# A change to a kernel

A Trainium2 kernel in Tile for eight cores. Each change is traced through the code before it is run; then its result is given, and at the end why.

## The inputs

From the reference program:

~~~python
kernel_name = 'mk_perceiver_d1_seqx_r4_7af662'
~~~

The reference program's inputs, by name, type and shape, before any split over the cores:

~~~text
x: bfloat16 [64, 32, 256]
ctx_1024: bfloat16 [64, 257, 256]
L0_xattn_Wq: bfloat16 [256, 256]
L0_xattn_bq: bfloat16 [256]
L0_xattn_Wk: bfloat16 [256, 256]
L0_xattn_bk: bfloat16 [256]
L0_xattn_Wv: bfloat16 [256, 256]
L0_xattn_bv: bfloat16 [256]
L0_xattn_Wo: bfloat16 [256, 256]
L0_xattn_bo: bfloat16 [256]
L0_attn_ln1_w: bfloat16 [256]
L0_attn_ln2_w: bfloat16 [256]
L0_attn_time_decay: bfloat16 [256]
L0_attn_time_first: bfloat16 [256]
L0_attn_time_mix_k: bfloat16 [256]
L0_attn_time_mix_v: bfloat16 [256]
L0_attn_time_mix_r: bfloat16 [256]
L0_attn_W_key: bfloat16 [256, 256]
L0_attn_W_value: bfloat16 [256, 256]
L0_attn_W_recept: bfloat16 [256, 256]
L0_attn_W_out: bfloat16 [256, 256]
L0_attn_time_mix_k2: bfloat16 [256]
L0_attn_time_mix_r2: bfloat16 [256]
L0_attn_W_key2: bfloat16 [256, 1024]
L0_attn_W_value2: bfloat16 [1024, 256]
L0_attn_W_recept2: bfloat16 [256, 256]
L0_ffn_w_gate: bfloat16 [8, 256]
L0_ffn_W1: bfloat16 [8, 256, 1024]
L0_ffn_b1: bfloat16 [8, 1024]
L0_ffn_W2: bfloat16 [8, 1024, 256]
L0_ffn_b2: bfloat16 [8, 256]
~~~

## The kernel

This version passes the check below. Parts that the changes do not touch are left out, as marked.

~~~python
import contextlib
from concourse import bass, mybir
from concourse.masks import make_identity
from concourse.kernels.custom_comms.operand import get_peer_info
from concourse.libnrt import PhysicalAddress, logical_to_physical_core_id
F32 = mybir.dt.float32
BF = mybir.dt.bfloat16
I32 = mybir.dt.int32
U32 = mybir.dt.uint32
ALU = mybir.AluOpType
ACT = mybir.ActivationFunctionType
AX = mybir.AxisListType
WAIT = {"v": 1000, "s": 1000, "pe": 1000}
CORES = ("core_a", "core_b", "hbm")
NB, T, C = 8, 32, 256
NK = 257
NE, HID = 8, 1024
CAP = 128
E20 = 485165195.40979
EM20 = 2.061153622438558e-09
A_ = "L0_attn_"
class VT:
    def __init__(self, rec, shape, alloc, psum, prev):
        self.rec, self.shape, self.alloc, self.psum, self.prev = rec, list(shape), alloc, psum, prev
        self.real, self.acc = None, []
    def __getitem__(self, idx):
        return VAP(self, idx, [])
    def get(self):
        if self.real is None:
            self.real = self.alloc()
        return self.real
class VAP:
    def __init__(self, vt, idx, chain, tok=None, scale=1.0):
        self.vt, self.idx, self.chain, self.tok, self.scale = vt, idx, chain, tok, scale
    def region(self):
        idx = self.idx if isinstance(self.idx, tuple) else (self.idx,)
        out = []
        for d, n in enumerate(self.vt.shape):
            i = idx[d] if d < len(idx) else slice(None)
            if isinstance(i, slice):
                lo, hi, st = i.indices(n)
                out.append((lo, hi, st))
            else:
                out.append((i, i + 1, 1))
        return out
    @property
    def shape(self):
        idx = self.idx if isinstance(self.idx, tuple) else (self.idx,)
        ints = [d for d, i in enumerate(idx) if not isinstance(i, slice)]
        return [-(-(hi - lo) // st) for d, (lo, hi, st) in enumerate(self.region()) if d not in ints]
    def size(self):
        n = 1
        for lo, hi, st in self.region()[1:]:
            n *= max(1, -(-(hi - lo) // st))
        return n * self.scale
    def _add(self, name, a, k):
        return VAP(self.vt, self.idx, self.chain + [(name, a, k)], self.tok, self.scale)
    def __getitem__(self, idx):
        return self._add("__getitem__", (idx,), {})
    def rearrange(self, *a, **k):
        return self._add("rearrange", a, k)
    def unsqueeze(self, *a, **k):
        return self._add("unsqueeze", a, k)
    def to_broadcast(self, *a, **k):
        return self._add("to_broadcast", a, k)
    def dyn(self, reg, tok):
        r = self._add("shape_from_register", (reg,), {})
        r.tok, r.scale = tok, 0.5
        return r
    def get(self):
        ap = self.vt.get()[self.idx]
        for name, a, k in self.chain:
            ap = getattr(ap, name)(*a, **k)
        return ap
class Op:
    __slots__ = ("i", "eng", "fn", "dur", "lat", "deps", "succ", "prio", "npred", "est", "dma", "start", "cols", "bonus", "alt", "fill")
class Recorder:
    def __init__(self, tc, engines):
        self.tc, self.ops, self.engines, self.lastdma, self.filler, self.rate = tc, [], engines, None, None, 1.05
        self.grp, self.gscale, self.bonus = None, 1.0, 0
    def proxy(self, name):
        return Proxy(self, name)
    @contextlib.contextmanager
    def group(self, scale=1.0):
        self.grp, self.gscale = [], scale
        yield
        self.grp = None
    def add(self, eng, fn, reads, writes, dur, lat, dma=0, after=(), alt=None):
        if self.grp:
            o = self.grp[0]
            o.fn.append(fn)
            o.dur += dur * self.gscale
        else:
            o = Op()
            o.i, o.eng, o.fn, o.dur, o.lat, o.dma, o.cols = len(self.ops), eng, [fn], dur, lat, dma, 0
            o.deps, o.succ, o.fill, o.bonus, o.alt = {}, [], None, self.bonus, alt
            if self.grp is not None:
                o.dur *= self.gscale
                self.grp.append(o)
            self.ops.append(o)
        for a in after:
            o.deps[a.i] = 0
        for ap, wr in [(a, False) for a in reads] + [(a, True) for a in writes]:
            vt, reg = ap.vt, ap.region()
            if vt.prev is not None:
                for p, _, _ in vt.prev.acc:
                    if p is not o:
                        o.deps[p.i] = max(o.deps.get(p.i, 0), 1)
            for p, pr, pw in vt.acc:
                if p is o:
                    continue
                over = all(a0 < b1 and b0 < a1 for (a0, a1, _), (b0, b1, _) in zip(reg, pr))
                if wr or pw or (vt.psum and (p.eng != eng)):
                    if over or vt.psum:
                        o.deps[p.i] = max(o.deps.get(p.i, 0), 2 if over and pw else 1)
            vt.acc.append((o, reg, wr))
            if ap.tok is not None:
                o.deps[ap.tok.i] = 1
        return o
    def lag(self, p, o):
        if p.eng == o.eng and not p.dma:
            return {"v": 125, "s": 150}.get(p.eng, 0) if o.deps.get(p.i) == 2 else 0
        return p.lat
    def schedule(self):
# ... lines 125 to 133 left out
        def enable(o):
            ready[o.eng].append(o)
            if o.alt:
                ready[o.alt[0]].append(o)
# ... lines 138 to 142 left out
        while len(order) - nfill < len(ops):
# ... lines 144 to 149 left out
            t, e = best
            if e == "pe" and not self.filler:
                if t > free["pe"]:
                    free["pe"], t = t, t + 93
            elif e == "pe" and t > 700:
                gap = t - max(free["pe"], 700)
                k = max(0, int((gap - 40) / 67))
# ... lines 157 to 166 left out
            if e in WAIT:
                for c in ready[e]:
                    if t < c.est and c.prio > o.prio + WAIT[e] and t + o.dur - c.est > c.est - t:
                        o = c
                if o.est > t:
                    free[e] = o.est
                    continue
            ready[o.eng].remove(o)
            if o.alt:
                ready[o.alt[0]].remove(o)
                if o.alt[0] == e:
                    o.eng, o.fn, o.dur, o.lat = o.alt
            if o.fill is not None:
                self.filler, cols = o.fill, max(cols, self.rate * max(t - 700, 0))
# ... lines 181 to 196 left out
    def keep_warm(self, fn):
        o = Op()
        o.i, o.eng, o.fn, o.start, o.dur, o.prio = -1, "pe", [fn], 0, 67, 0
        return o
    def emit(self):
        last = {}
        for o in self.schedule():
            for fn in o.fn:
                if o.eng in last:
                    with self.tc.issue_after(last[o.eng].ins):
                        r = fn()
                else:
                    r = fn()
                if r is not None:
                    last[o.eng] = r
        return last
class Either:
    def __init__(self, rec):
        self.rec = rec
    def __call__(self, out, a):
        rec, n, ps = self.rec, out.size(), a.vt.psum
        v, s = rec.engines["v"], rec.engines["s"]
        per = (1.04 if ps else 0.52) if a.vt.f32 or out.vt.f32 else (0.52 if ps else 0.26)
        alt = ("s", [lambda: s.copy(out.get(), a.get())], 50 + 0.836 * n + (0 if ps else 43), 160)
        return rec.add("v", lambda: v.tensor_copy(out.get(), a.get()), [a], [out], 66 + n * per, 150, alt=alt)
def res(a):
    if isinstance(a, VAP):
        return a.get()
    if isinstance(a, (list, tuple)):
        return type(a)(res(x) for x in a)
    return a
class Proxy:
    def __init__(self, rec, name):
        self.rec, self.name, self.eng = rec, name, rec.engines[name]
    def __getattr__(self, m):
        def call(*a, **k):
            aps = [x for x in a if isinstance(x, VAP)]
            writes = [k["out"]] if "out" in k and isinstance(k["out"], VAP) else aps[:1] if "out" not in k else []
            if "accum_out" in k:
                writes.append(k["accum_out"])
            reads = [x for x in aps if not any(x is w for w in writes)]
            reads += [v for kk, v in k.items() if isinstance(v, VAP) and kk not in ("out", "accum_out")]
            after, dma = (), 0
            e = self.name
            part = m in ("matmul", "tensor_scalar") or m == "tensor_tensor" and e == "g"
            n = max([x.size() for x in writes] + ([x.size() for x in reads[:1]] if not part else []) + [1])
            f32 = any(x.vt.f32 for x in reads[:1 if m == "tensor_scalar" else None] + writes)
# ... lines 244 to 249 left out
            elif e == "pe":
                four = m == "matmul" and reads[0].vt.f32
                dur, lat = max(27, n * 0.53 * (4 if four else 1)), 200
            elif e == "s":
                dur, lat = 50 + 0.836 * n + (0 if any(x.vt.psum for x in reads) else 43) + (93 if isinstance(k.get("bias"), VAP) else 0), 160
            elif e == "v":
# ... lines 256 to 260 left out
                dur, lat = 66 + n * per, 150
                dur += 60 * sum(x.size() <= 2 and x.vt.f32 for x in reads[1:])
                if "scan" in m:
                    dur = 66 + 2.08 * n
                if m == "memset":
                    dur = 60 + n / 4
            else:
                f32 = any(x.vt.f32 for x in writes)
                per = {"memset": 0.88, "tensor_copy": 0.88, "tensor_tensor": 2.1 if f32 else 1.67, "tensor_scalar": 3.6, "affine_select": 0.9}.get(m, 1.0)
                dur, lat = 100 + per * n, 160
            rec, eng = self.rec, self.eng
            def fn():
                return getattr(eng, m)(*[res(x) for x in a], **{kk: res(v) for kk, v in k.items()})
            o = rec.add(e, fn, reads, writes, dur, lat, dma, after)
            if e == "pe":
                lo, hi, _ = reads[0].region()[0]
                o.cols += n * (hi - lo) / 128
            if e == "sy" and dma:
                rec.lastdma = o
            return o
# ... lines 281 to 306 left out
def input_shard_spec():
    return {"x": (CORES, None, None), "ctx_1024": (CORES, None, None)}
def kernel(tc, ins, outs):
    nc = tc.nc
    engines = {"v": nc.vector, "s": nc.scalar, "g": nc.gpsimd, "pe": nc.tensor, "sy": nc.sync}
    rec = Recorder(tc, engines)
    V, S, G, PE, SY = [rec.proxy(e) for e in ("v", "s", "g", "pe", "sy")]
# ... lines 314 to 317 left out
    with contextlib.ExitStack() as es:
# ... lines 319 to 322 left out
        def vtile(pool, shape, dt, tag, bufs, psum):
            hist = slots.setdefault(tag, [])
            k = len(hist)
            prev = hist[k - bufs] if k >= bufs else None
            t = VT(rec, shape, lambda: pool.tile(shape, dt, tag=f"{tag}.{k % bufs}", bufs=1, name=f"{tag}_{k % bufs}"), psum, prev)
            t.f32 = dt == F32
            hist.append(t)
            return t
        hold = []
        def ptile(shape, tag, dt=F32):
            h = slots.get("ps_S", [])
            if tag == "S" and hold and len(h) % 4 == hold[0][0]:
                h.append(hold[0][1])
            return vtile(ps, shape, dt, "ps_" + tag, {"pj": 2, "S": 4, "pv": 1, "tr": 1}[tag], True)
        def pj(shape, dt=F32):
            return ptile(shape, "pj", dt)
        def ct(shape, dt, name, tag=None):
            return vtile(cst, shape, dt, "c_" + (tag or name), 1, False)
        def wt(shape, dt, name, bufs=2, tag=None):
            tag = tag or name
            wbufs.setdefault(tag, bufs)
            return vtile(wk, shape, dt, "w_" + tag, wbufs[tag], False)
        wbufs = {}
        x_sb = ct([128, 2, C], BF, "x_sb")
# ... lines 347 to 355 left out
        def cTb(b):
            b0, t = [x for x in cTs if x[0] <= b][-1]
            return t, (b - b0) * NK
        def wload(eng, name, tag):
            t = wt([128, 2, C], BF, name + "_ld", 2, tag)
            eng.dma_start(out=t[:], in_=ins[name][:, :].rearrange("(o p) c -> p o c", p=128))
            return t
        Wk_ld = wload(S, "L0_xattn_Wk", "den")
# ... lines 364 to 366 left out
        S.dma_start(out=bqrow[:], in_=ins["L0_xattn_bq"][:].rearrange("(c p) -> c p", p=128))
# ... lines 368 to 371 left out
        def spare():
            t = ptile([128, 128], "S")
            return t, rec.keep_warm(lambda: nc.tensor.matmul(t.get()[:], zero[:], zero[:], start=True, stop=True))
        spare0, rec.filler = spare()
        ident = ct([128, 128], BF, "ident")
        rec.add("g", lambda: make_identity(nc, ident[:].get()), [], [ident[:]], 620, 160)
        identf = ct([128, 128], F32, "identf")
        G.tensor_copy(identf[:], ident[:])
        mask4 = ct([128, 2, 4], F32, "mask4")
        V.memset(mask4[:], 0.25)
# ... lines 382 to 416 left out
        def rload(n, t=None, **kw):
            k, m = ins[n].shape
            if t is None:
                t = ct([128, k // 128, m], BF, n + "_sb", **kw)
            SY.dma_start(out=t[:], in_=ins[n][:, :].rearrange("(c p) m -> p c m", p=128))
            wr[n] = t
# ... lines 423 to 427 left out
        for i, n in enumerate(vnB):
            G.dma_start(out=vrB[2 * i:2 * i + 2, :], in_=ins[n][:].rearrange("(c p) -> c p", p=128))
        rload(A_ + "W_key2", tag="W1last")
        rload(A_ + "W_recept2", small[:, 3, :, :])
        gaterow = ct([NE, C], BF, "gaterow")
# ... lines 433 to 439 left out
        def load_half(i):
            e, w = halves[i]
            if w == 0:
                t = ct([128, 2, HID], BF, f"W1_{e}", tag="W1last" if e == NE - 1 else f"W1_{e}")
                SY.dma_start(out=t[:], in_=ins["L0_ffn_W1"][e, :, :].rearrange("(c p) m -> p c m", p=128))
                W1s[e] = t
            else:
                t = ct([128, 8, C], BF, f"W2_{e}")
                SY.dma_start(out=t[:], in_=ins["L0_ffn_W2"][e, :, :].rearrange("(c p) m -> p c m", p=128))
                W2s[e] = t
        def wT(ld, eng, name, tag):
            t = ct([128, 2, 256], BF, name + "_T")
            tp = ptile([128, 2, 256], tag, BF)
            for c in range(2):
                for o in range(2):
                    PE.transpose(tp[:, c, o * 128:(o + 1) * 128], ld[:, o, c * 128:(c + 1) * 128], ident[:])
            eng(t[:], tp[:])
            return t
        cen = ct([128, 2, C], BF, "cen")
        G.memset(cen[:], -1.0 / C)
        for c in range(2):
            G.tensor_tensor(cen[:, c, c * 128:(c + 1) * 128], ident[:], cen[:, c, c * 128:(c + 1) * 128], ALU.add)
        P_ = {"cen": cen}
        xmv = [ct([128, 2], F32, f"xmv{n}") for n in range(2)]
# ... lines 464 to 467 left out
        tp = ptile([128, 2], "tr", BF)
        PE.transpose(tp[:], bqrow[:], ident[0:2, 0:2])
        bqT = ct([128, 2], F32, "bqT")
        V.tensor_copy(bqT[:], tp[:])
# ... lines 472 to 474 left out
        def prep_sel():
            V.tensor_reduce(jm[:], ident[:].rearrange("p (j q) -> p j q", j=4), AX.X, ALU.add)
            sf = ct([128, 32], F32, "self")
            V.tensor_reduce(sf[:], ident[:].rearrange("p (j q) -> p q j", j=4), AX.X, ALU.add)
            V.tensor_copy(qsel[:], sf[:])
        def prep_x():
            tp = ptile([128, 2, 2, 128], "pv", BF)
            with rec.group():
                for n in range(2):
                    for c in range(2):
                        PE.transpose(tp[:, n, c, :], x_sb[:, n, c * 128:(c + 1) * 128], ident[:])
            copy(xT[:], tp[:])
        def query(n):
# ... lines 488 to 493 left out
            for c in range(2):
                PE.transpose(tp[:, c, :], xn[n][:, c * 128:(c + 1) * 128], ident[:])
            xnT = wt([128, 2, 128], BF, "xnT", 2, "O")
            copy(xnT[:], tp[:])
            qps = ptile([128, 2, 128], "S" if n == 0 else "tr")
# ... lines 499 to 501 left out
            QT = wt([128, 2, 128], BF, "QT", 2, "OT")
# ... lines 503 to 515 left out
        VL = [ct([128, 16, 17], BF, f"VL{n}") for n in range(2)]
        def last_keys(bs):
            nb, n, k0 = len(bs), bs[0] // 4, bs[0] % 4
            klp = ptile([128, 2, nb], "pv")
            for k, bt in enumerate(bs):
                t, o = cTb(bt)
                if k and cTb(bt - 1)[0] is t:
                    continue
                w = sum(cTb(x)[0] is t for x in bs)
# ... lines 525 to 540 left out
        def last_cols(n):
            for b4 in range(4):
                t, o = cTb(4 * n + b4)
                G.tensor_copy(clxs[n][:, :, b4, :], t[:, :, o + NK - 1:o + NK].to_broadcast([128, 2, 32]))
            G.tensor_copy(VL[n][:, :, 16], hsel[:].rearrange("p a g j -> p (a g j)"))
        def last_values(n):
            clx = clxs[n]
            vlp = ptile([128, C], "pv")
            for c in range(2):
                PE.matmul(vlp[:], clx[:, c, :, :].rearrange("p b r -> p (b r)"), WvT[:, c, :], start=c == 0, stop=c == 1)
            vlb = wt([128, C], BF, "vlb")
            copy(vlb[:], vlp[:])
            G.tensor_tensor(VL[n][:, :, 0:16], vlb[:].rearrange("p (h d) -> p h d", d=16),
                            VL[n][:, :, 16:17].to_broadcast([128, 16, 16]), ALU.mult)
        nmall = [ct([128, 4, 4], F32, f"nmall{n}") for n in range(2)]
        def attn_batch(b):
            n, b4 = b // 4, b % 4
            KT = wt([128, 2, 256], BF, "KT")
            ctx, c0 = cTb(b)
            kp = pj([128, 2, 256])
            with rec.group():
                for h in range(2):
                    for c in range(2):
                        PE.matmul(kp[:, h, :], WkT[:, c, h * 128:(h + 1) * 128],
                                  ctx[:, c, c0:c0 + 256], start=c == 0, stop=c == 1)
            copy(KT[:], kp[:])
            sp = [ptile([128, 2, 256], "S") for g in range(2)]
            with rec.group(0.55):
# ... lines 569 to 572 left out
            if b == 0:
                rec.ops[-1].fill = False
            if b == NB - 1:
                t, filler = spare()
# ... lines 577 to 579 left out
            P = wt([128, 4, 256], BF, "P", 3)
# ... lines 581 to 587 left out
            PT = wt([128, 8, 128], BF, "PT", 8)
# ... lines 589 to 600 left out
        def pe_transpose(b, PT):
            tp = ptile([128, 8, 128], "pj" if b == 6 else "S", BF)
            for i in range(8):
                PE.transpose(tp[:, i, :], Ps[b][:, i // 2, i % 2 * 128:(i % 2 + 1) * 128], ident[:])
            copy(PT[:], tp[:])
        plTs = [None, None]
        def last_probs(n):
            pl = wt([128, 4, 4], F32, "pl")
            V.tensor_tensor(pl[:], nmall[n][:], SLn[n][:], ALU.subtract)
            S.activation(plz[n][:, :, 0:4], pl[:], ACT.Exp)
            tp = ptile([128, 128], "tr" if n == 0 else "S", BF)
            PE.transpose(tp[:], plz[n][:].rearrange("p b r -> p (b r)"), ident[:])
            plT = wt([128, 128], BF, "plT")
            copy(plT[:], tp[:])
            plTs[n] = plT
        pvs = [None, None]
        def pv_batch(b, PT):
            n, b4 = b // 4, b % 4
            pv = pvs[n]
            with rec.group():
                for h in range(16):
                    hh, g, j = h // 8, (h // 4) % 2, h % 4
                    i = 2 * g + hh
                    for k in range(2):
                        PE.matmul(pv[32 * b4:32 * b4 + 32, h, :], PT[:, 2 * i + k, j * 32:j * 32 + 32],
                                  Vb[b][:, k, h, :], start=h + k == 0, stop=False)
        qsel = ct([128, 32], BF, "qsel")
        jm = ct([128, 4], F32, "jm")
        def pv_batch2(b, PT, tag):
# ... lines 630 to 632 left out
            with rec.group():
                for h in range(0, 16, 4):
                    i = 2 * (h // 4 % 2) + h // 8
                    for k in range(2):
                        PE.matmul(pv[:, h:h + 4, :], PT[:, 2 * i + k, :], Vb[b][:, k, h:h + 4, :], start=h + k == 0, stop=False)
            PE.matmul(pv[:], plTs[n][r, :], VL[n][r, :, :], start=False, stop=True)
            rcp = wt([128, 4], F32, "rec4", 4)
            V.reciprocal(rcp[:], pv[:, 0:16:4, 16])
            rm = wt([128, 4, 4], F32, "rm", 4)
            V.tensor_tensor(rm[:], rcp[:].unsqueeze(2).to_broadcast([128, 4, 4]), jm[:].unsqueeze(1).to_broadcast([128, 4, 4]), ALU.mult)
            O = wt([128, C], BF, "Om", 2, "y" if b4 < 2 else "x3")
# ... lines 644 to 646 left out
        def attn_out(n):
            plT = plTs[n]
            pv = pvs[n]
            with rec.group(0.4):
                for j in range(4):
                    for b4 in range(4):
                        r = slice(32 * b4, 32 * b4 + 32)
                        PE.matmul(pv[r, j:16:4, :], plT[r, j * 32:j * 32 + 32], VL[n][r, j:16:4, :], start=False, stop=j == 3)
            rcp = wt([128, 16], F32, "rec")
            V.reciprocal(rcp[:], pv[:, :, 16])
            O = wt([128, C], BF, "O")
# ... lines 658 to 662 left out
        for n in range(2):
            hTs.append(ct([128, 2, 4, 33], BF, f"hT{n}"))
            h2Ts.append(ct([128, 2, 4, 33], BF, f"h2T{n}"))
            Xs.append(ct([128, 2, 2, 4, 33], F32, f"X{n}"))
        def prep_small():
            mean = ct([128, 128], BF, "mean")
            G.memset(mean[:], 1.0 / C)
            P_["mean"] = mean
            for t in hTs + h2Ts:
                G.memset(t[:, :, :, 0:1], 0.0)
            for t in Xs:
                G.memset(t[:, :, :, :, 0:1].rearrange("p a c b o -> p (a c b) o"), 0.0)
        def prep_vec():
            vA = ct([128, len(vnA), 2], F32, "vA")
            tp = ptile([128, 2 * len(vnA)], "tr", BF)
            PE.transpose(tp[:], vrA[:], ident[0:2 * len(vnA), 0:2 * len(vnA)])
            V.tensor_copy(vA[:].rearrange("p a b -> p (a b)"), tp[:])
            fac = ct([128, 5, 2, 2], F32, "fac")
# ... lines 681 to 687 left out
        def mixw(wname, i):
            w, fac = wr[A_ + wname], P_["fac"]
            m = w.shape[2]
            r = ct([128, 2, 2, m], BF, wname + "_mx")
            for c in range(2):
                for s in range(2):
                    if i < 3:
                        G.tensor_tensor(r[:, c, s, :], w[:, c, :], fac[:, i, s, c:c + 1].to_broadcast([128, m]), ALU.mult)
                    else:
                        V.tensor_scalar(r[:, c, s, :], w[:, c, :], fac[:, i, s, c:c + 1], None, ALU.mult)
            P_[wname] = r
        def prep_vec2():
            vB = ct([128, len(vnB), 2], F32, "vB")
            tp = ptile([128, 2 * len(vnB)], "pv", BF)
            PE.transpose(tp[:], vrB[:], ident[0:2 * len(vnB), 0:2 * len(vnB)])
            V.tensor_copy(vB[:].rearrange("p a b -> p (a b)"), tp[:])
            P_["u"] = vB[:, 3, :]
# ... lines 705 to 720 left out
        def prep_wo():
# ... lines 722 to 732 left out
            with rec.group():
                for c in range(2):
                    PE.matmul(tp[:], P_["vBb"][:, 0, c:c + 1], WocT[:, c, :], start=c == 0, stop=False)
                    PE.matmul(tp[:], P_["vBb"][:, 1, c:c + 1], cen[:, c, :], start=False, stop=c == 1)
            copy(crow[0:1, :], tp[:])
            P_["crow"] = crow
        def prep_wo2():
            WoT = P_["WoT"] = wT(Wo_ld, copy, "Wo", "S")
            orow = ct([128, C], BF, "orow")
            G.memset(orow[:], 0.0)
            tp = ptile([1, C], "S")
            with rec.group():
                for c in range(2):
                    PE.matmul(tp[:], P_["vBb"][:, 0, c:c + 1], WoT[:, c, :], start=c == 0, stop=False)
                for c in range(2):
                    PE.matmul(tp[:, c * 128:(c + 1) * 128], P_["vBb"][:, 1, c:c + 1], ident[:], start=False, stop=c == 1)
            copy(orow[0:1, :], tp[:])
            P_["orow"] = orow
        cwb = ct([128, 2, NE], BF, "cwb")
        cwrow = ct([NE, 2, 128], BF, "cwrow")
        cwall = ct([128, 2, NE], F32, "cwall")
        xbt = ct([128, 2, C], BF, "xbt")
        Ab = ct([128, 2, NE], BF, "Ab")
        rk = ct([128, 2, NE], F32, "rk")
        yts = [ct([128, 2, 128], BF, f"yt{k}") for k in range(2)]
        def prep_b():
            iot32 = ct([128, 128], I32, "iot32")
            G.iota(iot32[:], pattern=[[1, 128]], base=1, channel_multiplier=0)
            iotb = ct([128, 128], BF, "iotb")
            G.tensor_copy(iotb[:], iot32[:])
            iot8 = ct([128, NE], F32, "iot8")
            G.tensor_scalar(iot8[:], iot32[:, 0:NE], -1.0, None, ALU.add)
            tri = ct([128, 128], BF, "tri")
            G.memset(tri[:], 1.0)
            G.affine_select(out=tri[:], in_=tri[:], compare_op=ALU.is_gt, fill=0.0, base=0,
                            pattern=[[1, 128]], channel_multiplier=-1)
            onec = ct([128, 1], BF, "onec")
            G.memset(onec[:], 1.0)
            for t in yts:
                G.memset(t[:], 0.0)
            P_.update(iotb=iotb, iot8=iot8, tri=tri, onec=onec)
        def prep_b2():
            tp = ptile([128, 2, 8], "S", BF)
            for c in range(2):
                PE.transpose(tp[:, c, :], gaterow[:, c * 128:(c + 1) * 128], ident[0:8, 0:8])
            gT = ct([128, 2, 8], BF, "gT")
            V.tensor_copy(gT[:], tp[:])
            P_["gT"] = gT
            tp = ptile([128, 64], "S", BF)
            PE.transpose(tp[:], b1row[:], ident[0:64, 0:64])
            b1T = ct([128, 64], F32, "b1T")
            V.tensor_copy(b1T[:], tp[:])
            P_["b1T"] = b1T
        OTs, Us = [None, None], [None, None]
        def rstd(var, e, name):
            r = wt([128, 128], F32, name, 4, "rs")
            S.activation(r[:], var, ACT.Ln, bias=eps[:, e:e + 1])
            S.activation(r[:], r[:], ACT.Exp, scale=-0.5)
            return r
        def bc2(r):
            return r[:].unsqueeze(1).to_broadcast([128, 2, 128])
        xr = [ct([128, C], F32, f"xr{n}") for n in range(2)]
        def residual(n):
            at = ptile([128, C], "pv" if n == 0 else "pj")
            with rec.group():
                for c in range(2):
                    PE.matmul(at[:], OTs[n][:, c, :], P_["WoT"][:, c, :], start=c == 0, stop=False)
                PE.matmul(at[:], P_["ones"][:], P_["orow"][:], start=False, stop=False)
                for c in range(2):
                    PE.matmul(at[:, c * 128:(c + 1) * 128], Us[n][:, c, :], identf[:], start=False, stop=c == 1)
            V.tensor_tensor(xr[n][:], at[:], x_sb[:, n, :], ALU.add)
        def chain(n, O):
            a = (lambda sh, dt=F32: ptile(sh, "pv", dt)) if n == 0 else (lambda sh, dt=F32: ptile(sh, "pj", dt))
            b = (lambda sh, dt=F32: ptile(sh, "tr", dt)) if n == 0 else (lambda sh, dt=F32: ptile(sh, "S", dt))
            mean, u_ = P_["mean"], P_["u"]
            hT, h2T, X = hTs[n], h2Ts[n], Xs[n]
            r4 = lambda t: t.rearrange("p c (b t) -> p c b t", t=32)
            b4 = lambda t: t[:].rearrange("p (b t) -> p b t", t=32).unsqueeze(1).to_broadcast([128, 2, 4, 32])
            def meansq(src, name):
                sq = wt([128, 2, 128], BF, "sq", 3)
                S.activation(sq[:], src, ACT.Square)
                var = b([128, 128])
                with rec.group():
                    for c in range(2):
                        PE.matmul(var[:], mean[:], sq[:, c, :], start=c == 0, stop=c == 1)
                return var
            OT = wt([128, 2, 128], BF, "OT")
            OTs[n] = OT
            if n == 0:
                tp = b([128, 2, 128], BF)
                for c in range(2):
                    PE.transpose(tp[:, c, :], O[:, c * 128:(c + 1) * 128], ident[:])
            else:
                tp = b([128, 2, 128])
                for b4_ in range(4):
                    with rec.group():
                        for c in range(2):
                            PE.matmul(tp[:, c, 32 * b4_:32 * b4_ + 32], O[b4_][:, c * 128:(c + 1) * 128], qsel[:], start=True, stop=True)
            copy(OT[:], tp[:])
            x1 = a([128, 2, 128])
            with rec.group():
                for o in range(2):
                    for c in range(2):
                        PE.matmul(x1[:, o, :], P_["cen"][:, c, o * 128:(o + 1) * 128], xT[:, n, c, :], start=o + c == 0, stop=False)
                    PE.matmul(x1[:, o, :], P_["crow"][:, o * 128:(o + 1) * 128], P_["ones"][:], start=False, stop=False)
            with rec.group():
                for o in range(2):
                    for c in range(2):
                        PE.matmul(x1[:, o, :], P_["WocT"][:, c, o * 128:(o + 1) * 128], OT[:, c, :], start=False, stop=o + c == 2)
            var = meansq(x1[:], "1")
            rs = rstd(var[:], 1, "rs1")
            V.tensor_tensor(hT[:, :, :, 1:33], r4(x1[:]), b4(rs), ALU.mult)
            rx = rstd(var[:], 0, "rsx")
            x1s = wt([128, 2, 128], F32, "x1s")
            copy(x1s[:], x1[:])
            xnl = wt([128, 2, 128], F32, "xnl")
            G.tensor_tensor(xnl[:], x1s[:], bc2(rx), ALU.mult)
            def mixmm(dst, W, m, h):
                k = 0
                for c in range(2):
                    for s in range(2):
                        PE.matmul(dst, W[:, c, s, m * 128:(m + 1) * 128], h[:, c, :, 1 - s:33 - s], start=k == 0, stop=k == 3)
                        k += 1
            kps = a([128, 2, 128])
            with rec.group():
                for m in range(2):
                    mixmm(kps[:, m, :], P_["W_key"], m, hT)
            vps = b([128, 2, 128])
            with rec.group():
                for m in range(2):
                    mixmm(vps[:, m, :], P_["W_value"], m, hT)
            rr = a([128, 2, 128])
            with rec.group():
                for m in range(2):
                    mixmm(rr[:, m, :], P_["W_recept"], m, hT)
            if n == 0:
                prep_wo2()
                prep_b2()
            E = wt([128, 2, 2, 128], F32, "E")
            S.activation(E[:, 0, :, :], kps[:], ACT.Exp)
            for c in range(2):
                S.activation(E[:, 1, c, :], kps[:, c, :], ACT.Exp, bias=u_[:, c:c + 1])
            vs = wt([128, 2, 128], F32, "vs")
            copy(vs[:], vps[:])
            sg = wt([128, 2, 128], F32, "sg")
            S.activation(sg[:], rr[:], ACT.Exp, scale=-1.0)
            V.tensor_scalar(X[:, 1, :, :, 1:33], r4(E[:, 0, :, :]), E20, EM20, ALU.min, ALU.max)
            V.tensor_scalar(E[:, 1, :, :], E[:, 1, :, :], E20, EM20, ALU.min, ALU.max)
            Sc = wt([128, 2, 2, 4, 33], F32, "Sc")
            D0 = P_["D0"]
            fl = lambda t: t.rearrange("p c b t -> p (c b t)")
            V.tensor_tensor_scan(fl(Sc[:, 1]), fl(D0[:, 1]), fl(X[:, 1]), 0.0, ALU.mult, ALU.add)
            den = wt([128, 2, 128], F32, "den")
            V.scalar_tensor_tensor(r4(den[:]), Sc[:, 1, :, :, 0:32], 1e-8, r4(E[:, 1, :, :]), ALU.add, ALU.add)
            G.tensor_tensor(X[:, 0, :, :, 1:33], X[:, 1, :, :, 1:33], r4(vs[:]), ALU.mult)
            V.tensor_tensor_scan(fl(Sc[:, 0]), fl(D0[:, 0]), fl(X[:, 0]), 0.0, ALU.mult, ALU.add)
            V.tensor_scalar(sg[:], sg[:], 2.0 ** 60, 1.0, ALU.min, ALU.add)
            ev = wt([128, 2, 128], F32, "ev")
            G.tensor_tensor(ev[:], E[:, 1, :, :], vs[:], ALU.mult)
            V.tensor_tensor(den[:], den[:], sg[:], ALU.mult)
            S.activation(den[:], den[:], ACT.Ln)
            S.activation(den[:], den[:], ACT.Exp, scale=-1.0)
            num = wt([128, 2, 128], F32, "num")
            V.tensor_tensor(r4(num[:]), Sc[:, 0, :, :, 0:32], r4(ev[:]), ALU.add)
            y = wt([128, 2, 128], BF, "y")
            V.tensor_tensor(y[:], num[:], den[:], ALU.mult)
            x2 = a([128, 2, 128])
            with rec.group():
                for o in range(2):
                    PE.matmul(x2[:, o, :], identf[:], xnl[:, o, :], start=o == 0, stop=False)
            with rec.group():
                for o in range(2):
                    for c in range(2):
                        PE.matmul(x2[:, o, :], wr[A_ + "W_out"][:, c, o * 128:(o + 1) * 128], y[:, c, :], start=False, stop=o + c == 2)
            var2 = meansq(x2[:], "2")
            rs2 = rstd(var2[:], 2, "rs2")
            V.tensor_tensor(h2T[:, :, :, 1:33], r4(x2[:]), b4(rs2), ALU.mult)
            x2s = wt([128, 2, 128], F32, "x2s", 2, "num")
            copy(x2s[:], x2[:])
            xx = wt([128, 2, 128], F32, "xx", 2, "vs")
            G.tensor_tensor(xx[:], x1s[:], x2s[:], ALU.add)
            k2 = wt([128, 8, 128], BF, "k2", 2, "E")
            for u in range(4):
                kp = (a if u % 2 == 0 and n == 0 else b)([128, 2, 128])
                with rec.group():
                    for q in range(2):
                        mixmm(kp[:, q, :], P_["W_key2"], 2 * u + q, h2T)
                rl = wt([128, 2, 128], BF, "rl")
                S.activation(rl[:], kp[:], ACT.Relu)
                V.tensor_tensor(k2[:, 2 * u:2 * u + 2, :], rl[:], rl[:], ALU.mult)
            zp = b([128, 2, 128])
            with rec.group():
                for m in range(2):
                    mixmm(zp[:, m, :], P_["W_recept2"], m, h2T)
            z = wt([128, 2, 128], F32, "z", 2, "sg")
            S.activation(z[:], zp[:], ACT.Exp, scale=-1.0)
            V.tensor_scalar(z[:], z[:], 2.0 ** 60, None, ALU.min)
            S.activation(z[:], z[:], ACT.Ln, bias=1.0)
            S.activation(z[:], z[:], ACT.Exp, scale=-1.0)
            v2 = a([128, 2, 128])
            for o in range(2):
              with rec.group():
                for ht in range(8):
                    PE.matmul(v2[:, o, :], wr[A_ + "W_value2"][:, ht, o * 128:(o + 1) * 128], k2[:, ht, :], start=ht == 0, stop=ht == 7)
            ch = wt([128, 2, 128], F32, "ch", 2, "ev")
            V.tensor_tensor(ch[:], v2[:], z[:], ALU.mult)
            x3 = wt([128, 2, 128], BF, "x3")
            V.tensor_tensor(x3[:], ch[:], xx[:], ALU.add)
            U = wt([128, 2, 128], F32, "U")
            G.tensor_tensor(U[:], ch[:], x2s[:], ALU.add)
            Us[n] = U
            if n == 1:
                residual(n)
            xc = a([128, 2, 128])
            with rec.group():
                for o in range(2):
                    for c in range(2):
                        PE.matmul(xc[:, o, :], P_["cen"][:, c, o * 128:(o + 1) * 128], x3[:, c, :], start=c == 0, stop=c == 1)
            var3 = meansq(xc[:], "3")
            rs3 = rstd(var3[:], 0, "rs3")
            xbT = wt([128, 2, 128], BF, "xbT")
            V.tensor_tensor(xbT[:], xc[:], bc2(rs3), ALU.mult)
            lp = a([128, NE])
            with rec.group():
                for c in range(2):
                    PE.matmul(lp[:], xbT[:, c, :], P_["gT"][:, c, :], start=c == 0, stop=c == 1)
            tp = b([128, 2, 128], BF)
            with rec.group():
                for c in range(2):
                    PE.transpose(tp[:, c, :], xbT[:, c, :], ident[:])
            S.copy(xbt[:, n, :], tp[:].rearrange("p c t -> p (c t)"))
            lg = wt([128, NE], F32, "lg")
            V.tensor_copy(lg[:], lp[:])
            top = wt([128, 8], F32, "top")
            V.max(top[:], lg[:])
            ix = wt([128, 8], U32, "ix")
            V.max_index(ix[:], top[:], lg[:])
            ixf = wt([128, 2], F32, "ixf")
            V.tensor_copy(ixf[:], ix[:, 0:2])
            sel = wt([128, NE], F32, "sel")
            V.tensor_scalar(sel[:], P_["iot8"][:], ixf[:, 0:1], None, ALU.is_equal)
            V.scalar_tensor_tensor(Ab[:, n, :], P_["iot8"][:], ixf[:, 1:2], sel[:], ALU.is_equal, ALU.add)
            rp = b([128, NE])
            with rec.group():
                if n:
                    PE.matmul(rp[:], P_["ones"][:], Ab[:, 0, :], start=True, stop=False)
                PE.matmul(rp[:], P_["tri"][:], Ab[:, n, :], start=n == 0, stop=True)
            V.scalar_tensor_tensor(rk[:, n, :], rp[:], 1.0, Ab[:, n, :], ALU.add, ALU.mult)
            nt = wt([128, 1], F32, "nt")
            V.tensor_scalar(nt[:], top[:, 0:1], -1.0, None, ALU.mult)
            ex = wt([128, NE], F32, "ex")
            esum = wt([128, 1], F32, "esum")
            S.activation(ex[:], lg[:], ACT.Exp, bias=nt[:], accum_out=esum[:])
            exs.append(ex)
            V.reciprocal(esum[:], esum[:])
            V.scalar_tensor_tensor(cwall[:, n, :], ex[:], esum[:], Ab[:, n, :], ALU.mult, ALU.mult)
            V.tensor_copy(cwb[:, n, :], cwall[:, n, :])
            if n == 0:
                residual(n)
        pts = []
        prep_small()
# ... lines 994 to 997 left out
        for b in range(NB):
# ... lines 999 to 1010 left out
            if b == 2:
                prep_wo()
                last_values(0)
                mixw("W_key2", 3)
                mixw("W_recept2", 4)
            if b == 3:
                last_probs(0)
                last_values(1)
                for n in ("W_out", "W_value2"):
                    rload(A_ + n)
            if b == 4:
                prep_b()
            if b == 5:
                pvs[0] = ptile([128, 16, 17], "pv")
                for k in range(4):
                    pv_batch(k, pts[k])
                O0 = attn_out(0)
            if b == 7:
                last_probs(1)
                pe_transpose(6, pts[6])
                pe_transpose(7, pts[7])
                O1 = [pv_batch2(k, pts[k], "pv" if k < 6 else "pj") for k in range(4, 8)]
        for i in range(2 * NE):
            load_half(i)
        chain(0, O0)
        chain(1, O1)
        table = rec.add("s", lambda: nc.scalar.preload_act_table_set("gelu_and_others"), [t[:] for t in exs], [], 1283, 0)
        cp = ptile([1, NE], "tr")
        with rec.group():
            for n in range(2):
                PE.matmul(cp[:], P_["onec"][:], Ab[:, n, :], start=n == 0, stop=n == 1)
        ci = ct([1, NE], I32, "ci")
        V.tensor_scalar(ci[:], cp[:], 1.0, float(CAP), ALU.max, ALU.min)
        cm = ct([1, 1], F32, "cm")
        V.tensor_reduce(cm[:], cp[:], AX.X, ALU.max)
        cmi = ct([1, 1], I32, "cmi")
        V.tensor_copy(cmi[:], cm[:])
        toks = {}
        def shapes(e, num):
            eng = engines[e]
            regs = [eng.alloc_register(f"cnt{num}{e}_{x}") for x in range(NE)]
            tok = VT(rec, [1], None, False, None)
            def load():
                eng.load(regs, ci[0:1, 0:NE].get())
            def move(x):
                dims = lambda r: [(1, r), (128, num)] if num else [(1, r)]
                return lambda: eng.move_shape([eng.shape_register(x), eng.shape_register(x + 1)], [dims(regs[x]), dims(regs[x + 1])])
            with rec.group():
                rec.add(e, load, [ci[:]], [tok[:]], 520, 0)
                rec.add(e, move(0), [tok[:]], [], 330, 0, 0, [table] if e == "s" else [])
            toks[e, 0] = toks[e, 1] = rec.ops[-1]
            for x in range(2, NE, 2):
                toks[e, x] = toks[e, x + 1] = rec.add(e, move(x), [tok[:]], [], 330, 0)
        for e, num in (("pe", 0), ("s", 0), ("v", 2)):
            shapes(e, num)
        def dyn(p, ap, e):
            return ap.dyn(p.eng.shape_register(e), toks[p.name, e])
        comb = ptile([128, 2, C], "pv")
        ob = ct([128, 2, C], BF, "ob")
        iotb = P_["iotb"]
        for e in range(NE):
            Pd = wt([128, 2, 128], BF, "Pd", 3)
            Pw = wt([128, 2, 128], BF, "Pw", 3)
            for n in range(2):
                V.tensor_scalar(Pd[:, n, :], iotb[:], rk[:, n, e:e + 1], None, ALU.is_equal)
            for n in range(2):
                V.tensor_scalar(Pw[:, n, :], iotb[:], rk[:, n, e:e + 1], cwall[:, n, e:e + 1], ALU.is_equal, ALU.mult)
            xp = pj([128, 2, 128])
            with rec.group():
                for c in range(2):
                    for n in range(2):
                        PE.matmul(dyn(PE, xp[:, c, :], e), xbt[:, n, c * 128:(c + 1) * 128], dyn(PE, Pd[:, n, :], e), start=n == 0, stop=n == 1)
            xs = wt([128, 2, 128], BF, "xs", 2, "KT")
            V.tensor_copy(dyn(V, xs[:], e), dyn(V, xp[:], e))
            h1 = []
            for u in range(4):
                hp = ptile([128, 2, 128], "S")
                with rec.group():
                    for q in range(2):
                        ht = u * 2 + q
                        for c in range(2):
                            PE.matmul(dyn(PE, hp[:, q, :], e), W1s[e][:, c, ht * 128:(ht + 1) * 128], dyn(PE, xs[:, c, :], e),
                                      start=c == 0, stop=c == 1)
                if u % 2 == 0:
                    h1.append(wt([128, 4, 128], BF, "h1", 8, "PT"))
                for q in range(2):
                    k = e * 8 + u * 2 + q
                    S.activation(dyn(S, h1[u // 2][:, u % 2 * 2 + q, :], e), dyn(S, hp[:, q, :], e), ACT.Gelu,
                                 bias=P_["b1T"][:, k:k + 1])
            yp = pj([128, 2, 128])
            for d in range(2):
                with rec.group():
                    for ht in range(8):
                        PE.matmul(dyn(PE, yp[:, d, :], e), W2s[e][:, ht, d * 128:(d + 1) * 128], dyn(PE, h1[ht // 4][:, ht % 4, :], e),
                                  start=ht == 0, stop=ht == 7)
            yt = yts[e % 2]
            V.tensor_copy(dyn(V, yt[:], e), dyn(V, yp[:], e))
            tp = ptile([128, 4, 128], "tr", BF)
            with rec.group():
                for n in range(2):
                    PE.transpose(tp[:, n, :], Pw[:, n, :], ident[:])
            with rec.group():
                for d in range(2):
                    PE.transpose(tp[:, 2 + d, :], yt[:, d, :], ident[:])
            pyt = wt([128, 4, 128], BF, "pyt", 3, "P")
            V.tensor_copy(pyt[:], tp[:])
            with rec.group():
                for n in range(2):
                    PE.matmul(comb[:, n, :], pyt[:, n, :], pyt[:, 2:4, :].rearrange("p d c -> p (d c)"), start=e + n == 0, stop=e == NE - 1 and n == 1)
            if e == 0:
                tp = ptile([NE, 2, 128], "tr", BF)
                for n in range(2):
                    PE.transpose(tp[:, n, :], cwb[:, n, :], ident[:])
                V.tensor_copy(cwrow[:], tp[:])
                for n in range(2):
                    PE.matmul(comb[:, n, :], cwrow[:, n, :], b2row[:], start=False, stop=False)
        def second_pass():
            def tile(pool, shape, dt, tag):
                return pool.tile(shape, dt, tag=tag, bufs=1, name=tag.replace(".", "_"))
            R = {k: v.get() for k, v in dict(rk=rk, cw=cwall, xbt=xbt, iotb=iotb, ident=ident, b1T=P_["b1T"]).items()}
            for e in range(NE):
                pd = tile(wk, [128, 2, 128], BF, "w_Pd.0")
                pw = tile(wk, [128, 2, 128], BF, "w_Pw.0")
                for n in range(2):
                    nc.vector.tensor_scalar(pd[:, n, :], R["iotb"][:], float(CAP), R["rk"][:, n, e:e + 1], ALU.add, ALU.is_equal)
                    nc.vector.tensor_scalar(pw[:, n, :], pd[:, n, :], R["cw"][:, n, e:e + 1], None, ALU.mult)
                xp = tile(ps, [128, 2, 128], F32, "ps_pj.0")
                for c in range(2):
                    for n in range(2):
                        nc.tensor.matmul(xp[:, c, :], R["xbt"][:, n, c * 128:(c + 1) * 128], pd[:, n, :], start=n == 0, stop=n == 1)
                xs = tile(wk, [128, 2, 128], BF, "w_KT.0")
                nc.vector.tensor_copy(xs[:], xp[:])
                h1 = tile(wk, [128, 8, 128], BF, "w_PT.0")
                for u in range(4):
                    hp = tile(ps, [128, 2, 128], F32, "ps_pj.1")
                    for q in range(2):
                        ht = u * 2 + q
                        for c in range(2):
                            nc.tensor.matmul(hp[:, q, :], W1s[e].get()[:, c, ht * 128:(ht + 1) * 128], xs[:, c, :], start=c == 0, stop=c == 1)
                    for q in range(2):
                        k = e * 8 + u * 2 + q
# ... lines 1152 to 1159 left out
                for n in range(2):
                    nc.tensor.transpose(tp[:, n, :], pw[:, n, :], R["ident"][:])
                    nc.tensor.transpose(tp[:, 2 + n, :], yt[:, n, :], R["ident"][:])
                pyt = tile(wk, [128, 4, 128], BF, "w_P.0")
                nc.vector.tensor_copy(pyt[:], tp[:])
# ... lines 1165 to 1176 left out
~~~

## The check

Each version is built for the chip and then run in the instruction-level simulator with its race detector on. The run must end, and the outputs must be finite and agree with the reference within bounds. A version can fail by a data race, a semaphore race, a deadlock, NaN or inf, wrong values, a read of memory that it has not written, or a refusal by the build. The simulator fills memory that was never written with NaN and refuses most reads of bytes that still belong to an earlier tile. Tile gives a tile its slot at its first write; tiles of one tag take their slots in the order in which the code first writes them, while other ready work may be reordered; a deadlock over slots is found when the kernel is built. The race detector takes semaphore waits and drains, with what follows from them, as order. Queue order serves between TensorE's matmuls and transposes, except in the row-tile case below; on another engine it does not order a compute instruction's write after an earlier compute instruction's read, whatever the distance. It also counts as data races, when nothing orders them, two engines on one PSUM bank and 32-partition quadrant, reads included; two matmuls from different row tiles of one tiling mode into one bank and quadrant; and two Pool instructions in which different Q7 cores both read or both write the same 16 partitions, the cores being counted from each operand's start partition. A wait on an engine's compute instruction covers its earlier compute instructions. Most reads of SBUF or PSUM bytes last written under another tensor's name are refused, padding included.

## Change 1, to the kernel above

~~~diff
--- before.py
+++ after.py
@@ -799,7 +799,7 @@
                     PE.matmul(at[:], OTs[n][:, c, :], P_["WoT"][:, c, :], start=c == 0, stop=False)
                 PE.matmul(at[:], P_["ones"][:], P_["orow"][:], start=False, stop=False)
                 for c in range(2):
-                    PE.matmul(at[:, c * 128:(c + 1) * 128], Us[n][:, c, :], identf[:], start=False, stop=c == 1)
+                    PE.matmul(at[:, c * 128:(c + 1) * 128], Us[n][:, c, :], ident[:], start=False, stop=c == 1)
             V.tensor_tensor(xr[n][:], at[:], x_sb[:, n, :], ALU.add)
         def chain(n, O):
             a = (lambda sh, dt=F32: ptile(sh, "pv", dt)) if n == 0 else (lambda sh, dt=F32: ptile(sh, "pj", dt))
@@ -845,7 +845,7 @@
             rx = rstd(var[:], 0, "rsx")
             x1s = wt([128, 2, 128], F32, "x1s")
             copy(x1s[:], x1[:])
-            xnl = wt([128, 2, 128], F32, "xnl")
+            xnl = wt([128, 2, 128], BF, "xnl")
             G.tensor_tensor(xnl[:], x1s[:], bc2(rx), ALU.mult)
             def mixmm(dst, W, m, h):
                 k = 0
@@ -899,7 +899,7 @@
             x2 = a([128, 2, 128])
             with rec.group():
                 for o in range(2):
-                    PE.matmul(x2[:, o, :], identf[:], xnl[:, o, :], start=o == 0, stop=False)
+                    PE.matmul(x2[:, o, :], ident[:], xnl[:, o, :], start=o == 0, stop=False)
             with rec.group():
                 for o in range(2):
                     for c in range(2):
@@ -912,6 +912,15 @@
             xx = wt([128, 2, 128], F32, "xx", 2, "vs")
             G.tensor_tensor(xx[:], x1s[:], x2s[:], ALU.add)
             k2 = wt([128, 8, 128], BF, "k2", 2, "E")
+            zp = b([128, 2, 128])
+            with rec.group():
+                for m in range(2):
+                    mixmm(zp[:, m, :], P_["W_recept2"], m, h2T)
+            z = wt([128, 2, 128], F32, "z", 2, "sg")
+            S.activation(z[:], zp[:], ACT.Exp, scale=-1.0)
+            V.tensor_scalar(z[:], z[:], 2.0 ** 60, None, ALU.min)
+            S.activation(z[:], z[:], ACT.Ln, bias=1.0)
+            S.activation(z[:], z[:], ACT.Exp, scale=-1.0)
             for u in range(4):
                 kp = (a if u % 2 == 0 and n == 0 else b)([128, 2, 128])
                 with rec.group():
@@ -920,15 +929,6 @@
                 rl = wt([128, 2, 128], BF, "rl")
                 S.activation(rl[:], kp[:], ACT.Relu)
                 V.tensor_tensor(k2[:, 2 * u:2 * u + 2, :], rl[:], rl[:], ALU.mult)
-            zp = b([128, 2, 128])
-            with rec.group():
-                for m in range(2):
-                    mixmm(zp[:, m, :], P_["W_recept2"], m, h2T)
-            z = wt([128, 2, 128], F32, "z", 2, "sg")
-            S.activation(z[:], zp[:], ACT.Exp, scale=-1.0)
-            V.tensor_scalar(z[:], z[:], 2.0 ** 60, None, ALU.min)
-            S.activation(z[:], z[:], ACT.Ln, bias=1.0)
-            S.activation(z[:], z[:], ACT.Exp, scale=-1.0)
             v2 = a([128, 2, 128])
             for o in range(2):
               with rec.group():
@@ -938,7 +938,7 @@
             V.tensor_tensor(ch[:], v2[:], z[:], ALU.mult)
             x3 = wt([128, 2, 128], BF, "x3")
             V.tensor_tensor(x3[:], ch[:], xx[:], ALU.add)
-            U = wt([128, 2, 128], F32, "U")
+            U = wt([128, 2, 128], BF, "U")
             G.tensor_tensor(U[:], ch[:], x2s[:], ALU.add)
             Us[n] = U
             if n == 1:
@@ -1064,7 +1064,7 @@
         for e, num in (("pe", 0), ("s", 0), ("v", 2)):
             shapes(e, num)
         def dyn(p, ap, e):
-            return ap.dyn(p.eng.shape_register(e), toks[p.name, e])
+            return ap.dyn(p.eng.shape_register(e), toks[p.name, e]) if e else ap
         comb = ptile([128, 2, C], "pv")
         ob = ct([128, 2, C], BF, "ob")
         iotb = P_["iotb"]
@@ -1081,7 +1081,7 @@
                     for n in range(2):
                         PE.matmul(dyn(PE, xp[:, c, :], e), xbt[:, n, c * 128:(c + 1) * 128], dyn(PE, Pd[:, n, :], e), start=n == 0, stop=n == 1)
             xs = wt([128, 2, 128], BF, "xs", 2, "KT")
-            V.tensor_copy(dyn(V, xs[:], e), dyn(V, xp[:], e))
+            V.tensor_copy(xs[:], xp[:])
             h1 = []
             for u in range(4):
                 hp = ptile([128, 2, 128], "S")
~~~

### Trace

1. Hunks in order.
   - `residual`: `identf` becomes `ident` (PSUM `at`).
   - `xnl`: F32 becomes BF.
   - x2's first group: `identf` becomes `ident`.
   - The `zp`/`z` block moves ahead of the `kp` loop (tags "tr"/"S", "sg").
   - `U`: F32 becomes BF.
   - `dyn` returns the plain access when `e` is 0.
   - The `xs` copy loses `dyn` on both operands, for every `e` (tags "KT", "ps_pj").

2. Are the matmul operands still consistent? `Us[n]` and `xnl` are now BF, and each meets BF `ident`. Both remain [128,128] slices, and `G.tensor_tensor` writes them whole from F32 SBUF tiles, which Pool may read. Pool already writes BF elsewhere (`cen`). The start flags are untouched: x2 starts at o=0 only, and `at` starts at c=0 of the first product. Both tiles shrink. The types are legal.

3. Is the rounding harmful? `xnl` and `U` each gain one BF rounding, about 0.2 to 0.4 percent of an element. `x3` was BF already, so the router input already carried that size of error. Only a near tie between experts could be moved. The check's bounds are not printed, so a small risk stays.

4. Does the moved `zp` break a slot? For n=0, "tr" has one buffer: order was var2, kp1, kp3, zp, and becomes var2, zp, kp1, kp3. The only PSUM reader of `zp` is the first `Exp`, recorded before kp1 is created, so kp1's `vt.prev.acc` contains it. For n=1 the "S" tiles rotate with the same count. `z` takes "sg" k=1 then k=3; at k=3 the previous tile is z of n=0, whose last reader `ch` is already recorded. `h2T` is written before both blocks. No cycle or missing dependency appears.

5. Does static access at e=0 read anything unwritten? `Pd` is written at all 128 columns for both n. `xp` gets 2 × 128 F32 columns, `xs` all, `hp` all, `h1` 8 × 128, `yp` all, `yt` all. Columns past the count have zero `Pd`, so `xp` is zero there and Gelu of the bias is finite. `Pw` is zero in those rows. The e=0 trip is complete.

6. A dependency went with the token: on ScalarE, `move(0)` was recorded after `table`, so e=0's Gelu followed the preload. Could Gelu now run under the wrong set? It needs `rk` of both chains, and may in principle precede `table`. The Trainium skill states that a back-end pass puts a table load before every activation needing one, so this is a matter of time. PE and V registers for e=0 are simply unused; e=1 still has its token.

7. Now the `xs` copy for e=1. "ps_pj" has two slots, and each trip makes `xp` then `yp`, so `xp` of e=0, 1, ... 7 always shares one slot. The write is `PE.matmul(dyn(PE, xp[:, c, :], e), ...)`: with a count of, say, 60, columns 0..59 of each half are written. The read is `V.tensor_copy(xs[:], xp[:])`: columns 0..127 of each half. Columns 60..127 and 188..255 are not written by this tile.

8. What is in those columns? e=0 filled the slot in full, and a start flag clears bits, not data, as the Trainium skill's PSUM page says. The bytes are therefore finite, and PE reads only `dyn(PE, xs[:, c, :], e)`, so values would not change. NaN and wrong numbers are closed for this place.

9. Does the check permit the read? `VT.get` calls `pool.tile(...)` anew for each `xp`, so e=1's tile differs from e=0's, and the earlier tile owns the unwritten columns. Both carry the name string `ps_pj_0` or `ps_pj_1`, so a test purely on that string would let the read through. A test on tiles refuses it. The printed code does not show whether the pool makes names unique. In the passing lines the other partly written target that is read whole, `yt`, is a persistent tile cleared by memset, and its source `yp` is read under the same dynamic extent, so no printed passing line exercises such a read. The middle trip e=4 and last e=7 repeat the case whenever the count is below 128; 256 tokens with two choices over eight experts average 64.

10. Weighing: races, slots, types and tables close. The read of `xp` columns owned by the preceding trip's tile is met at e=1, on every schedule, with almost any counts. The shared name string is what could save it. The forecast is a refused read of another tile's bytes, with a pass as the alternative.

Verdict before the run: it reads memory that it has not written, or goes out of bounds (chance of passing: 42 in 100).

### Result

The version read memory that it had not written, or went out of bounds.

~~~text
concourse.bass_interp.WorkerFailure: Worker process crashed during simulation: 1 (exit code 1), 2 (exit code 1), 3 (exit code 1), 4 (exit code 1), 5 (exit code 1), 6 (exit code 1), 7 (exit code 1), 8 (exit code 1)
Worker 1 raised RuntimeError: Attempt to read data for psum tensor ps_pj_1_1799 (id: 112) accessed memory that's potentially conflicting with
- ps_pj_1_1749 (line 327, id: 108)
~~~

## Trying a fix

Step 9 found this fault. `ps_pj_1_1799` (id 112) is an `xp` with `e` above 0, read whole by `V.tensor_copy(xs[:], xp[:])`; `ps_pj_1_1749` (id 108), which alone carries line 327, is likely the preceding `xp` in that slot, still owning the columns past the count.

~~~diff
--- before.py
+++ after.py
@@ -1082,5 +1082,5 @@
                         PE.matmul(dyn(PE, xp[:, c, :], e), xbt[:, n, c * 128:(c + 1) * 128], dyn(PE, Pd[:, n, :], e), start=n == 0, stop=n == 1)
             xs = wt([128, 2, 128], BF, "xs", 2, "KT")
-            V.tensor_copy(xs[:], xp[:])
+            V.tensor_copy(dyn(V, xs[:], e), dyn(V, xp[:], e))
             h1 = []
             for u in range(4):
~~~

The copy now reads exactly the columns that the matmuls of the same `e` wrote, and the later matmuls read no more of `xs`. For `e` of 0 all three stay static and whole. The reads of `hp` and `yp` already match their writes. What remains is what the refusal hid: the BF rounding of `xnl` and `U`, which may move a near tie in the router, and the static first trip. Both look small. Chance of passing: 86 in 100.

The patched version passed the check.

The run confirms that the copy's static read was the fault. It does not prove the BF roundings, the moved `zp` block or the static `e == 0` accesses one by one, and the patched version was not run on a chip. The patch cures the fault: the copy no longer takes columns that its trip did not write. It gives up the change's full-width `xs` copy for `e` above 0. The writer could be mended instead: `Pd` is written whole, so static matmuls into `xp` would cover all the columns that the copy reads. No run here tested that.

The try puts the near tie in the router down to both roundings. In the printed lines only `xnl` can reach the router; `U` is read by `residual` alone, which writes `xr`.

## Why change 1 failed

The deciding rule is the check's: most reads of SBUF or PSUM bytes last written under another tensor's name are refused, this copy's among them, whether or not a later instruction uses them. Before the change `dyn` stood on both sides of the `xs` copy, with the extent that the matmuls into `xp` had.

On values, only the checker objects. The stale columns are finite products, `first_mm` clears bits and not data (PSUM skill page), and the next matmul reads only `dyn(PE, xs[:, c, :], e)`. Chip behaviour was not run.

The trace in hindsight. The forecast of a refused read was right, by the right cause. Steps 7 and 9 decided it: dynamic write, full read, new tile in the same slot.

Step 9's "Both carry the name string `ps_pj_0` or `ps_pj_1`" is false of the built tensors, whose names the message shows with distinct suffixes. Step 10's "The shared name string is what could save it" falls with it. That doubt rested on a guess about the pool.

The BF roundings (step 3), the moved `zp` (step 4) and the `e == 0` Gelu without its token (step 6) all stand in the patched version. Its pass shows that together they do not fail the check; no run tested any of them alone.

To carry over. When a register-sized access is made static on a reader, check that earlier writes to that same tile cover the full range. For a tile made anew each trip they must come in that trip; for a persistent tile, such as `yt`, one memset serves. A reused slot, in PSUM or SBUF, otherwise exposes the earlier tile's bytes, and the check refuses most such reads even if no later instruction uses them.
